# A change to a kernel

A Trainium2 kernel in Tile for eight cores. Each change is traced through the code before it is run; then its result is given, and at the end why.

## The inputs

From the reference program:

~~~python
kernel_name = 'mk_adj_preln_d2_adj_512_a450c2'
def setup_float32(seed: int = 0):
    np.random.seed(seed)
    _w = jnp.asarray
    def _rec_inputs():
        import jax
        import jax.numpy as jnp
        _gk = jax.random.key(0)
        x = -0.0002928 + 1 * jax.random.normal(jax.random.fold_in(_gk, 1), (128, 128, 512), jnp.float32)
        _a = jax.random.bernoulli(jax.random.fold_in(_gk, 2), 0.03125, (128, 128, 128))
        _a = jnp.logical_or(_a, jnp.swapaxes(_a, -1, -2))
        _a = jnp.logical_or(_a, jnp.eye(128, dtype=bool))
        _af = _a.astype(jnp.float32)
        _af = _af * jax.random.uniform(jax.random.fold_in(_gk, 3), (128, 128, 128), jnp.float32, 0.05, 1)
        adj = _af
        _nm = jnp.ones((128, 128), dtype=bool)
        nodemask = jnp.where(_nm, 1.0, 0.0).astype(jnp.float32)
        return x, adj, nodemask
    x, adj, nodemask = _rec_inputs()
    def _L0_gnn_setup():
        import jax, jax.numpy as jnp
        import numpy as np
        B, N, DIN, DOUT, K = (4, 2048, 512, 512, 3)
        key = jax.random.key(0)
        ks = jax.random.split(key, 8)
        X = jax.random.normal(ks[0], (B, N, DIN), dtype=jnp.float32)
        A = jax.random.uniform(ks[1], (B, N, N), dtype=jnp.float32)
        Wv = jax.random.normal(ks[2], (DIN, DOUT), dtype=jnp.float32) * 0.02
        bv = jax.random.normal(ks[3], (DOUT,), dtype=jnp.float32) * 0.02
        aw = jax.random.normal(ks[4], (2 * DOUT, 1), dtype=jnp.float32) * 0.05
        ab = jax.random.normal(ks[5], (1,), dtype=jnp.float32) * 0.05
        Wk = jax.random.normal(ks[6], (K, DIN, DOUT), dtype=jnp.float32) * 0.02
        bk = jax.random.normal(ks[7], (K, DOUT), dtype=jnp.float32) * 0.02
        return {'X': X, 'A': A, 'Wv': Wv, 'bv': bv, 'aw': aw, 'ab': ab, 'Wk': Wk, 'bk': bk}
    _L0_gnn_all = _L0_gnn_setup()
    _L0_gnn_in = {k: v for k, v in _L0_gnn_all.items() if k in ('Wv', 'bv', 'aw', 'ab', 'Wk', 'bk', )}
    del _L0_gnn_all
    def _L1_gnn_setup():
        import jax, jax.numpy as jnp
        import numpy as np
        B, N, IN_DIM, ATT_DIM = (2, 8192, 512, 512)
        key = jax.random.key(0)
        k1, k2, k3, k4 = jax.random.split(key, 4)
        X = jax.random.normal(k1, (B, N, IN_DIM), dtype=jnp.float32)
        adj = jax.random.uniform(k2, (B, N, N), dtype=jnp.float32)
        mask = jnp.ones((B, N), dtype=jnp.float32)
        Wqk = jax.random.normal(k3, (IN_DIM, 2 * ATT_DIM), dtype=jnp.float32) / np.sqrt(IN_DIM)
        Wv = jax.random.normal(k4, (IN_DIM, IN_DIM), dtype=jnp.float32) / np.sqrt(IN_DIM)
        return {'X': X, 'adj': adj, 'mask': mask, 'Wqk': Wqk, 'Wv': Wv}
    _L1_gnn_all = _L1_gnn_setup()
    _L1_gnn_in = {k: v for k, v in _L1_gnn_all.items() if k in ('Wqk', 'Wv', )}
    del _L1_gnn_all
    return {
        "x": x,
        "adj": adj,
        "nodemask": nodemask,
        "L0_gnn_Wv": _L0_gnn_in["Wv"],
        "L0_gnn_bv": _L0_gnn_in["bv"],
        "L0_gnn_aw": _L0_gnn_in["aw"],
        "L0_gnn_ab": _L0_gnn_in["ab"],
        "L0_gnn_Wk": _L0_gnn_in["Wk"],
        "L0_gnn_bk": _L0_gnn_in["bk"],
        "L1_gnn_Wqk": _L1_gnn_in["Wqk"],
        "L1_gnn_Wv": _L1_gnn_in["Wv"],
    }
def setup_inputs():
    return {k: jnp.asarray(v).astype(jnp.bfloat16) for k, v in setup_float32(0).items()}
~~~

## The kernel

This version passes the check below.

~~~python
from contextlib import ExitStack
from concourse import bass, mybir
from concourse.libnrt import ArmIdentity, PhysicalAddress, get_dma_mask_from_physical
from concourse.masks import make_identity
BF = mybir.dt.bfloat16
F32 = mybir.dt.float32
ALU = mybir.AluOpType
ACT = mybir.ActivationFunctionType
AX = mybir.AxisListType
ET = mybir.EngineType
NB = 16
D = 512
KC = D // 128
LN_EPS = 1e-5
INV_SCALE = 1.0 / (512.0 ** 0.5)
GROUPS = [(0, 2), (2, 4), (6, 4), (10, 4), (14, 2)]
WAVES = [(0, 2), (2, 2), (4, 2), (6, 2), (8, 2), (10, 2), (12, 2), (14, 1), (15, 1)]
DRAM_WAVES = 4
def input_shard_spec():
    c = ("core_a", "core_b", "hbm")
    return {
        "x": (c, None, None),
        "adj": (c, None, None),
        "nodemask": (c, None),
    }
def _phys_by_logical():
    phys = {}
    for k in range(512):
        a = ArmIdentity(k, n=512)
        phys[(a.node_id_4, a.logical)] = a.pa.phys
    return phys
class St:
    pass
def kernel(tc, ins, outs):
    nc = tc.nc
    x_d, adj_d, mask_d = ins["x"], ins["adj"], ins["nodemask"]
    out_d = outs[0]
    NG = len(GROUPS)
    with ExitStack() as es:
        def pool(name, bufs, **kw):
            return es.enter_context(tc.tile_pool(name=name, bufs=bufs, **kw))
        const = pool("const", 1)
        work = pool("work", 2)
        accp = pool("acc", 4, space=bass.MemoryType.PSUM)
        trp = pool("trp", 2, space=bass.MemoryType.PSUM)
        smp = pool("smp", 2, space=bass.MemoryType.PSUM)
        dpool = pool("dland", 1, space=bass.MemoryType.DRAM)
        recv = [const.tile([128, 7, n, D], BF, name=f"recv{i}") if i >= DRAM_WAVES else
                dpool.tile([7, n, 128, D], BF, name=f"recv{i}") for i, (s, n) in enumerate(WAVES)]
        cc = es.enter_context(tc.collective(
            replica_groups=[list(range(8))], shared_outs=[r[:] for r in recv], sems=len(WAVES)))
        xt = const.tile([128, NB, D], BF, name="xt")
        adj = const.tile([128, NB, 128], BF, name="adj")
        adjm = const.tile([128, NB, 128], BF, name="adjm")
        maskr = const.tile([4, NG, 128], BF, name="maskr")
        wk = [const.tile([128, KC, D], BF, name=f"wk{i}") for i in range(3)]
        wv0 = const.tile([128, KC, D], BF, name="wv0")
        wqk = const.tile([128, KC, 2 * D], BF, name="wqk")
        wv1 = const.tile([128, KC, D], BF, name="wv1")
        rows = const.tile([12, 128], BF, name="rows")
        bk = const.tile([128, 3, D], BF, name="bk")
        abt = const.tile([128, 1], BF, name="abt")
        wview = lambda w: w.rearrange("(k p) c -> p k c", p=128)
        bview = lambda t, a, b: t[a:b, :, :].rearrange("b i d -> i b d")
        ident = const.tile([128, 128], BF, name="ident")
        make_identity(nc, ident[:])
        mhalf = const.tile([128, 4], F32, name="mhalf")
        nc.gpsimd.memset(mhalf[:], -0.5)
        identf = const.tile([128, 128], F32, name="identf")
        nc.gpsimd.tensor_copy(identf[:], ident[:])
        nc.sync.dma_start(out=xt[:, 0, :], in_=x_d[0, :, :])
        nc.scalar.dma_start(out=wv0[:], in_=wview(ins["L0_gnn_Wv"][:, :]))
        nc.sync.dma_start(out=xt[:, 1, :], in_=x_d[1, :, :])
        nc.scalar.dma_start(out=rows[0:8, :], in_=ins["L0_gnn_aw"][:, :].rearrange("(r c) o -> r (c o)", c=128))
        nc.sync.dma_start(out=rows[8:12, :], in_=ins["L0_gnn_bv"][:].rearrange("(r c) -> r c", c=128))
        nc.sync.dma_start(out=wk[2][:], in_=wview(ins["L0_gnn_Wk"][2, :, :]))
        nc.sync.dma_start(out=abt[:], in_=ins["L0_gnn_ab"][:].partition_broadcast(128))
        nc.sync.dma_start(out=adj[:, 0:6, :], in_=bview(adj_d, 0, 6))
        nc.sync.dma_start(out=wk[1][:], in_=wview(ins["L0_gnn_Wk"][1, :, :]))
        nc.sync.dma_start(out=wqk[:], in_=wview(ins["L1_gnn_Wqk"][:, :]))
        nc.sync.dma_start(out=wk[0][:], in_=wview(ins["L0_gnn_Wk"][0, :, :]))
        nc.sync.dma_start(out=xt[:, 2:6, :], in_=bview(x_d, 2, 6))
        nc.sync.dma_start(out=bk[:], in_=ins["L0_gnn_bk"][:, :].partition_broadcast(128))
        nc.sync.dma_start(out=adjm[:], in_=mask_d[:, :].partition_broadcast(128))
        for g, (s, n) in enumerate(GROUPS):
            nc.sync.dma_start(out=maskr[0:n, g, :], in_=mask_d[s:s + n, :])
        nc.sync.dma_start(out=wv1[:], in_=wview(ins["L1_gnn_Wv"][:, :]))
        nc.sync.dma_start(out=xt[:, 6:10, :], in_=bview(x_d, 6, 10))
        nc.sync.dma_start(out=adj[:, 6:, :], in_=bview(adj_d, 6, NB))
        nc.sync.dma_start(out=xt[:, 10:NB, :], in_=bview(x_d, 10, NB))
        awbv = const.tile([128, 12], BF, name="awbv")
        u = const.tile([128, KC, 2], BF, name="u")
        c0 = const.tile([128, 2], F32, name="c0")
        bsum = const.tile([128, D], F32, name="bsum")
        M = const.tile([128, KC, D], BF, name="M")
        def transpose_w(wt, cofs, dst):
            for half in range(2):
                p = trp.tile([128, 2, KC, 128], BF, name="tr")
                for ci in range(2):
                    cch = half * 2 + ci
                    for k in range(KC):
                        nc.tensor.transpose(p[:, ci, k, :], wt[:, k, cofs + cch * 128:cofs + (cch + 1) * 128], ident[:])
                nc.scalar.copy(dst[:, half * 2:half * 2 + 2, :], p[:].rearrange("p a k c -> p a (k c)"))
        def prep_u1():
            pt = trp.tile([128, 1024], BF, name="tr")
            nc.tensor.transpose(pt[:, 0:12], rows[:, :], ident[0:12, 0:12])
            nc.vector.tensor_copy(awbv[:], pt[:, 0:12])
            wvT = work.tile([128, KC, D], BF, name="ahT")
            transpose_w(wv0, 0, wvT)
            bvb = work.tile([128, KC, 128], BF, name="ez")
            nc.vector.tensor_copy(bvb[:], awbv[:, 8:12].unsqueeze(2).to_broadcast([128, KC, 128]))
            return wvT, bvb
        def prep_u2(wvT, bvb):
            awr = awbv[:, 0:8].rearrange("p (t k) -> p k t", t=2)
            pu = smp.tile([128, D], F32, name="sm")
            for k in range(KC):
                for c in range(KC):
                    nc.tensor.matmul(pu[:, 2 * k:2 * k + 2], lhsT=wvT[:, c, k * 128:(k + 1) * 128], rhs=awr[:, c, :],
                                     start=(c == 0), stop=(c == KC - 1))
            nc.vector.tensor_copy(u[:].rearrange("p k t -> p (k t)"), pu[:, 0:8])
            pc = smp.tile([128, D], F32, name="sm")
            for t in range(2):
                for c in range(KC):
                    nc.tensor.matmul(pc[:, 0:1], lhsT=bvb[:, c, :], rhs=awbv[:, t * 4 + c:t * 4 + c + 1],
                                     start=(t == 0 and c == 0), stop=(t == 1 and c == KC - 1))
            nc.vector.tensor_tensor(c0[:, 0:1], pc[:, 0:1], abt[:], ALU.add)
            nc.vector.tensor_scalar(c0[:, 1:2], c0[:, 0:1], 0.2, None, ALU.mult)
        def prep_M1():
            wqT = work.tile([128, KC, D], BF, name="bhT")
            wkT = work.tile([128, KC, D], BF, name="bhT")
            transpose_w(wqk, 0, wqT)
            transpose_w(wqk, D, wkT)
            return wqT, wkT
        def prep_M2(wqT, wkT):
            for k in range(KC):
                p = accp.tile([128, D], F32, name="acc")
                for a in range(KC):
                    nc.tensor.matmul(p[:], lhsT=wqT[:, a, k * 128:(k + 1) * 128], rhs=wkT[:, a, :],
                                     start=(a == 0), stop=(a == KC - 1))
                nc.scalar.copy(M[:, k, :], p[:])
        bs = lambda b: slice(b * 128, (b + 1) * 128)
        def ln(xin, name):
            n = len(xin)
            mv = work.tile([128, 4, 2], F32, name=name + "mv")
            for b in range(n):
                st = work.tile([128, 6], F32, name=name + "st", bufs=4)
                nc.vector.bn_stats(st[:], xin[b])
                nc.vector.bn_aggr(mv[:, b, :], st[:])
            rstd = work.tile([128, 4], F32, name=name + "rs")
            nc.vector.tensor_scalar(rstd[:, 0:n], mv[:, 0:n, 1], LN_EPS, None, ALU.add)
            nc.gpsimd.tensor_tensor(rstd[:, 0:n], rstd[:, 0:n], mhalf[:, 0:n], ALU.pow)
            hs = []
            for b in range(n):
                h = work.tile([128, D], BF, name=name + "h", bufs=4)
                nc.vector.tensor_scalar(h[:], xin[b], mv[:, b, 0:1], rstd[:, b:b + 1], ALU.subtract, ALU.mult)
                hs.append(h)
            return hs
        def tr(hs, name):
            hT = work.tile([128, KC, 4 * 128], BF, name=name + "hT")
            for b2 in range(len(hs) // 2):
                p = trp.tile([128, 2, KC, 128], BF, name="tr")
                for bi in range(2):
                    for k in range(KC):
                        nc.tensor.transpose(p[:, bi, k, :], hs[2 * b2 + bi][:, k * 128:(k + 1) * 128], ident[:])
                nc.scalar.activation(
                    hT[:, :, b2 * 256:(b2 + 1) * 256].rearrange("p k (b i) -> p b k i", b=2), p[:], ACT.Relu)
            return hT
        G = [St() for _ in range(NG)]
        for g, (s, n) in enumerate(GROUPS):
            G[g].s, G[g].n = s, n
            G[g].x = [xt[:, s + b, :] for b in range(n)]
            G[g].x1, G[g].xb, G[g].y, G[g].z = [], [], [], []
        def l0_ln(g):
            G[g].h = ln(G[g].x, "a")
        def l0_tr(g):
            G[g].hT = tr(G[g].h, "a")
        def l0_xb(g):
            q = G[g]
            for b in range(q.n):
                xb = work.tile([128, D], F32, name="xb", bufs=4)
                nc.gpsimd.tensor_tensor(xb[:], q.x[b], bsum[:], ALU.add)
                q.xb.append(xb)
        def l0_s(g):
            q = G[g]
            n = q.n
            ps = smp.tile([128, D], F32, name="sm")
            for b in range(n):
                for k in range(KC):
                    nc.tensor.matmul(ps[:, 2 * b:2 * b + 2], lhsT=q.hT[:, k, bs(b)], rhs=u[:, k, :],
                                     start=(k == 0), stop=(k == KC - 1))
            sT = work.tile([128, 4, 2, 128], BF, name="s")
            nc.vector.tensor_copy(sT[:, 0:n, :, :], ps[:, 0:2 * n].rearrange("p (b t) -> p b t", t=2).unsqueeze(3)
                                  .to_broadcast([128, n, 2, 128]))
            q.sT = sT
        def l0_pre(g):
            q = G[g]
            n = q.n
            pre = smp.tile([128, 4, 128], F32, name="sm")
            for b in range(n):
                nc.tensor.matmul(pre[:, b, :], lhsT=q.sT[:, b, 0, :], rhs=ident[:], start=True, stop=False)
                nc.tensor.matmul(pre[:, b, :], lhsT=ident[:], rhs=q.sT[:, b, 1, :], start=False, stop=True)
            ez = work.tile([128, 4, 128], BF, name="ez")
            nc.scalar.activation(ez[:, 0:n, :], pre[:, 0:n, :], ACT.Exp, bias=c0[:, 0:1])
            ez2 = work.tile([128, 4, 128], BF, name="ez2")
            nc.scalar.activation(ez2[:, 0:n, :], pre[:, 0:n, :], ACT.Exp, bias=c0[:, 1:2], scale=0.2)
            al = work.tile([128, 4, 128], BF, name="al")
            nc.vector.tensor_tensor(ez[:, 0:n, :], ez[:, 0:n, :], ez2[:, 0:n, :], ALU.max)
            nc.vector.tensor_tensor(al[:, 0:n, :], ez[:, 0:n, :], adj[:, q.s:q.s + n, :], ALU.mult)
            rs = work.tile([128, 4], F32, name="rs")
            nc.vector.tensor_reduce(rs[:, 0:n], al[:, 0:n, :], AX.X, ALU.add)
            nc.vector.tensor_scalar(rs[:, 0:n], rs[:, 0:n], 1e-12, None, ALU.add)
            nc.vector.reciprocal(rs[:, 0:n], rs[:, 0:n])
            T = work.tile([128, 4, 128], BF, name="T")
            for b in range(n):
                nc.vector.tensor_scalar(T[:, b, :], al[:, b, :], rs[:, b:b + 1], None, ALU.mult)
            q.T = T
        def l0_TT(g):
            q = G[g]
            ptt = trp.tile([128, 8, 128], BF, name="tr")
            for b in range(q.n):
                nc.tensor.transpose(ptt[:, b, :], q.T[:, b, :], ident[:])
            q.TT = work.tile([128, 4, 128], BF, name="TT")
            nc.scalar.copy(q.TT[:, 0:q.n, :], ptt[:, 0:q.n, :])
        def l0_Y(g, b):
            q = G[g]
            p = accp.tile([128, D], F32, name="acc")
            for k in range(KC):
                nc.tensor.matmul(p[:], lhsT=q.hT[:, k, bs(b)], rhs=wk[2][:, k, :], start=(k == 0), stop=(k == KC - 1))
            y = work.tile([128, D], BF, name="y", bufs=4)
            nc.scalar.copy(y[:], p[:])
            q.y.append(y)
        def l0_Z(g, b):
            q = G[g]
            p = accp.tile([128, D], F32, name="acc")
            for k in range(KC):
                nc.tensor.matmul(p[:], lhsT=q.hT[:, k, bs(b)], rhs=wk[1][:, k, :], start=(k == 0), stop=False)
            nc.tensor.matmul(p[:], lhsT=q.TT[:, b, :], rhs=q.y[b][:], start=False, stop=True)
            z = work.tile([128, D], BF, name="z", bufs=4)
            nc.scalar.copy(z[:], p[:])
            q.z.append(z)
        def l0_H(g, b):
            q = G[g]
            p = accp.tile([128, D], F32, name="acc")
            for k in range(KC):
                nc.tensor.matmul(p[:], lhsT=q.hT[:, k, bs(b)], rhs=wk[0][:, k, :], start=(k == 0), stop=False)
            nc.tensor.matmul(p[:], lhsT=q.TT[:, b, :], rhs=q.z[b][:], start=False, stop=True)
            t = work.tile([128, D], BF, name="t", bufs=3)
            nc.vector.tensor_tensor(t[:], p[:], q.xb[b][:], ALU.add)
            x1 = work.tile([128, D], BF, name="x1", bufs=8)
            nc.vector.tensor_tensor(x1[:], t[:], q.x[b], ALU.max)
            q.x1.append(x1)
        def l1_ln(g):
            G[g].h2 = ln([t[:] for t in G[g].x1], "b")
        def l1_tr(g):
            G[g].h2T = tr(G[g].h2, "b")
        def l1_G(g):
            q = G[g]
            w = q.n * 128
            per = D // w
            q.GT = work.tile([128, KC, 512], BF, name="GT")
            for e0 in range(0, KC, per):
                p = accp.tile([128, per, w], F32, name="acc")
                for e in range(per):
                    for k in range(KC):
                        nc.tensor.matmul(p[:, e, :], lhsT=M[:, k, (e0 + e) * 128:(e0 + e + 1) * 128], rhs=q.h2T[:, k, 0:w],
                                         start=(k == 0), stop=(k == KC - 1))
                nc.scalar.copy(q.GT[:, e0:e0 + per, 0:w], p[:])
        def l1_S(g):
            q = G[g]
            n = q.n
            pS = smp.tile([128, 4, 128], F32, name="sm")
            for b in range(n):
                for e in range(KC):
                    nc.tensor.matmul(pS[:, b, :], lhsT=q.GT[:, e, bs(b)], rhs=q.h2T[:, e, bs(b)],
                                     start=(e == 0), stop=(e == KC - 1))
            sm = work.tile([128, 4, 128], F32, name="sm_")
            nc.vector.tensor_tensor(sm[:, 0:n, :], pS[:, 0:n, :], adjm[:, q.s:q.s + n, :], ALU.mult)
            q.w = work.tile([128, 4], F32, name="w")
            nc.vector.tensor_reduce(q.w[:, 0:n], sm[:, 0:n, :], AX.X, ALU.add)
        def l1_pw(g):
            q = G[g]
            n = q.n
            pw = smp.tile([128, D], F32, name="sm")
            nc.tensor.transpose(pw[0:n, 0:128], q.w[:, 0:n], identf[:])
            wr = work.tile([4, 128], F32, name="wr")
            nc.vector.scalar_tensor_tensor(wr[0:n, :], pw[0:n, 0:128], INV_SCALE, maskr[0:n, g, :], ALU.mult, ALU.mult)
            mx = work.tile([4, 4], F32, name="mx")
            nc.vector.tensor_reduce(mx[0:n, 0:1], wr[0:n, :], AX.X, ALU.max, negate=True)
            er = work.tile([4, 128], F32, name="er")
            nc.scalar.activation(er[0:n, :], wr[0:n, :], ACT.Exp, bias=mx[0:n, 0:1], accum_out=mx[0:n, 1:2])
            nc.vector.reciprocal(mx[0:n, 2:3], mx[0:n, 1:2])
            nc.vector.tensor_scalar(er[0:n, :], er[0:n, :], mx[0:n, 2:3], None, ALU.mult)
            q.er = er
        def l1_pp(g):
            q = G[g]
            n = q.n
            pp = smp.tile([128, D], F32, name="sm")
            nc.tensor.transpose(pp[:, 0:n], q.er[0:n, :], identf[0:n, 0:n])
            q.p = work.tile([128, 4], F32, name="p")
            nc.vector.tensor_copy(q.p[:, 0:n], pp[:, 0:n])
        def l1_v_mm(g, b):
            q = G[g]
            p = accp.tile([128, D], F32, name="acc")
            for k in range(KC):
                nc.tensor.matmul(p[:], lhsT=q.h2T[:, k, bs(b)], rhs=wv1[:, k, :], start=(k == 0), stop=(k == KC - 1))
            return p
        def l1_v_out(g, b, p):
            q = G[g]
            nc.vector.scalar_tensor_tensor(q.x[b], p[:], q.p[:, b:b + 1], q.x1[b][:], ALU.mult, ALU.add)
            done = q.s + b + 1
            for wv, (s0, n) in enumerate(WAVES):
                if s0 + n == done:
                    send(wv)
        phys_of = _phys_by_logical()
        out_v = out_d[:, :, :].rearrange("(r b) i d -> i r b d", r=8)
        out_f = out_d[:, :, :].rearrange("(r b) i d -> r (b i d)", r=8)
        def send(wv):
            s0, n = WAVES[wv]
            sem = cc.sems[wv]
            sv = xt[:, s0:s0 + n, :]
            for arm in tc.SwitchCoreId([ET.Pool, ET.SP]):
                rank = arm.logical % 8
                if rank == 0:
                    if wv == 0:
                        cc.wait_entry_barrier(synchronizes=[r[:] for r in recv])
                    inc = 0
                    for r in range(1, 8):
                        inc += bin(get_dma_mask_from_physical(phys_of[(arm.node_id_4, arm.logical + r)], arm.pa.phys)).count("1")
                    nc.sync.dma_start(out=out_v[:, 0, s0:s0 + n, :], in_=sv)
                    cc.wait_inc(sem, inc, acquire=[recv[wv][:]])
                    if wv < DRAM_WAVES:
                        nc.sync.dma_start(out=out_f[1:8, s0 * 128 * D:(s0 + n) * 128 * D],
                                          in_=recv[wv][:].rearrange("r b i d -> r (b i d)"))
                    else:
                        for b in range(n):
                            nc.sync.dma_start(out=out_v[:, 1:8, s0 + b, :], in_=recv[wv][:, :, b, :])
                else:
                    tgt = phys_of[(arm.node_id_4, arm.logical - rank)]
                    pa = PhysicalAddress.from_phys(tgt, node_id=arm.node_id_4)
                    dst = (recv[wv][rank - 1, :, :, :].rearrange("b i d -> i b d") if wv < DRAM_WAVES
                           else recv[wv][:, rank - 1, :, :])
                    cc.remote_dma(dst, sv, remote_sem=sem, pid=pa.pnc, routing_id=pa.rid,
                                  dma_engine_mask=get_dma_mask_from_physical(arm.pa.phys, tgt))
        def prep_pool():
            nc.gpsimd.tensor_tensor(bsum[:], bk[:, 0, :], bk[:, 1, :], ALU.add)
            nc.gpsimd.tensor_tensor(bsum[:], bsum[:], bk[:, 2, :], ALU.add)
        def prep_adjm(g):
            q = G[g]
            sl = slice(q.s, q.s + q.n)
            nc.gpsimd.tensor_tensor(adjm[:, sl, :], adj[:, sl, :], adjm[:, sl, :], ALU.mult)
        with tc.manual_schedule(engines={ET.PE}):
            l0_ln(0)
            up = prep_u1()
            l0_tr(0)
            prep_u2(*up)
            l0_s(0)
            prep_pool()
            mt = None
            for g in range(NG + 1):
                q = G[g] if g < NG else None
                p1 = g - 1 if g >= 1 else None
                nx = g + 1 if g + 1 < NG else None
                if q:
                    if g == 0:
                        l0_Y(g, 0)
                        l0_pre(g)
                        l0_xb(g)
                        for b in range(1, q.n):
                            l0_Y(g, b)
                        mt = prep_M1()
                    else:
                        for b in range(q.n):
                            l0_Y(g, b)
                if p1 is not None:
                    l1_tr(p1)
                if q:
                    l0_TT(g)
                    for b in range(q.n):
                        l0_Z(g, b)
                if nx is not None:
                    l0_ln(nx)
                if g == 0:
                    prep_M2(*mt)
                    prep_adjm(0)
                if p1 is not None:
                    l1_G(p1)
                if q:
                    for b in range(q.n // 2):
                        l0_H(g, b)
                if p1 is not None:
                    l1_S(p1)
                if q:
                    for b in range(q.n // 2, q.n):
                        l0_H(g, b)
                if p1 is not None:
                    l1_pw(p1)
                if nx is not None:
                    l0_tr(nx)
                    l0_xb(nx)
                    prep_adjm(nx)
                vps = []
                if p1 is not None:
                    n1 = G[p1].n
                    for b in range(n1 // 2):
                        vps.append(l1_v_mm(p1, b))
                    if nx is not None:
                        l0_s(nx)
                    l1_pp(p1)
                    for b in range(n1 // 2):
                        l1_v_out(p1, b, vps[b])
                    if q:
                        l1_ln(g)
                    for b in range(n1 // 2, n1):
                        l1_v_out(p1, b, l1_v_mm(p1, b))
                    if nx is not None:
                        l0_pre(nx)
                else:
                    l1_ln(g)
                    l0_s(nx)
                    l0_pre(nx)
~~~

## The check

Each version is built for the chip and then run in the instruction-level simulator with its race detector on. The run must end, and the outputs must be finite and agree with the reference within bounds. A version can fail by a data race, a semaphore race, a deadlock, NaN or inf, wrong values, a read of memory that it has not written, or a refusal by the build. The simulator fills memory that was never written with NaN and refuses most reads of bytes that still belong to an earlier tile. Tile gives a tile its slot at its first write; tiles of one tag take their slots in the order in which the code first writes them, while other ready work may be reordered; a deadlock over slots is found when the kernel is built.

## Change 1, to the kernel above

~~~diff
--- before.py
+++ after.py
@@ -13,9 +13,10 @@
 KC = D // 128
 LN_EPS = 1e-5
 INV_SCALE = 1.0 / (512.0 ** 0.5)
-GROUPS = [(0, 2), (2, 4), (6, 4), (10, 4), (14, 2)]
-WAVES = [(0, 2), (2, 2), (4, 2), (6, 2), (8, 2), (10, 2), (12, 2), (14, 1), (15, 1)]
-DRAM_WAVES = 4
+GROUPS = [(2 * i, 2) for i in range(8)]
+WAVES = [(0, 2), (2, 2), (4, 2), (6, 2), (8, 2), (10, 2), (12, 1), (13, 1), (14, 1), (15, 1)]
+DRAM_WAVES = 2
+GN = 2
 def input_shard_spec():
     c = ("core_a", "core_b", "hbm")
     return {
@@ -52,7 +53,7 @@
         xt = const.tile([128, NB, D], BF, name="xt")
         adj = const.tile([128, NB, 128], BF, name="adj")
         adjm = const.tile([128, NB, 128], BF, name="adjm")
-        maskr = const.tile([4, NG, 128], BF, name="maskr")
+        maskr = const.tile([GN, NG, 128], BF, name="maskr")
         wk = [const.tile([128, KC, D], BF, name=f"wk{i}") for i in range(3)]
         wv0 = const.tile([128, KC, D], BF, name="wv0")
         wqk = const.tile([128, KC, 2 * D], BF, name="wqk")
@@ -139,31 +140,32 @@
                                      start=(a == 0), stop=(a == KC - 1))
                 nc.scalar.copy(M[:, k, :], p[:])
         bs = lambda b: slice(b * 128, (b + 1) * 128)
-        def ln(xin, name):
-            n = len(xin)
-            mv = work.tile([128, 4, 2], F32, name=name + "mv")
-            for b in range(n):
-                st = work.tile([128, 6], F32, name=name + "st", bufs=4)
-                nc.vector.bn_stats(st[:], xin[b])
-                nc.vector.bn_aggr(mv[:, b, :], st[:])
-            rstd = work.tile([128, 4], F32, name=name + "rs")
-            nc.vector.tensor_scalar(rstd[:, 0:n], mv[:, 0:n, 1], LN_EPS, None, ALU.add)
-            nc.gpsimd.tensor_tensor(rstd[:, 0:n], rstd[:, 0:n], mhalf[:, 0:n], ALU.pow)
+        def ln_stats(q, b, xin, name):
+            if b == 0:
+                q.mv = work.tile([128, GN, 2], F32, name=name + "mv")
+            st = work.tile([128, 6], F32, name=name + "st", bufs=4)
+            nc.vector.bn_stats(st[:], xin)
+            nc.vector.bn_aggr(q.mv[:, b, :], st[:])
+        def ln_rstd(q, name):
+            n = q.n
+            q.rstd = work.tile([128, GN], F32, name=name + "rs")
+            nc.vector.tensor_scalar(q.rstd[:, 0:n], q.mv[:, 0:n, 1], LN_EPS, None, ALU.add)
+            nc.gpsimd.tensor_tensor(q.rstd[:, 0:n], q.rstd[:, 0:n], mhalf[:, 0:n], ALU.pow)
+        def ln_norm(q, xin, name):
             hs = []
-            for b in range(n):
+            for b in range(q.n):
                 h = work.tile([128, D], BF, name=name + "h", bufs=4)
-                nc.vector.tensor_scalar(h[:], xin[b], mv[:, b, 0:1], rstd[:, b:b + 1], ALU.subtract, ALU.mult)
+                nc.vector.tensor_scalar(h[:], xin[b], q.mv[:, b, 0:1], q.rstd[:, b:b + 1], ALU.subtract, ALU.mult)
                 hs.append(h)
             return hs
         def tr(hs, name):
-            hT = work.tile([128, KC, 4 * 128], BF, name=name + "hT")
-            for b2 in range(len(hs) // 2):
-                p = trp.tile([128, 2, KC, 128], BF, name="tr")
-                for bi in range(2):
-                    for k in range(KC):
-                        nc.tensor.transpose(p[:, bi, k, :], hs[2 * b2 + bi][:, k * 128:(k + 1) * 128], ident[:])
-                nc.scalar.activation(
-                    hT[:, :, b2 * 256:(b2 + 1) * 256].rearrange("p k (b i) -> p b k i", b=2), p[:], ACT.Relu)
+            n = len(hs)
+            hT = work.tile([128, KC, GN * 128], BF, name=name + "hT")
+            p = trp.tile([128, 2, KC, 128], BF, name="tr")
+            for b in range(n):
+                for k in range(KC):
+                    nc.tensor.transpose(p[:, b, k, :], hs[b][:, k * 128:(k + 1) * 128], ident[:])
+                nc.scalar.activation(hT[:, :, b * 128:(b + 1) * 128], p[:, b, :, :], ACT.Relu)
             return hT
         G = [St() for _ in range(NG)]
         for g, (s, n) in enumerate(GROUPS):
@@ -171,7 +173,11 @@
             G[g].x = [xt[:, s + b, :] for b in range(n)]
             G[g].x1, G[g].xb, G[g].y, G[g].z = [], [], [], []
         def l0_ln(g):
-            G[g].h = ln(G[g].x, "a")
+            q = G[g]
+            for b in range(q.n):
+                ln_stats(q, b, q.x[b], "a")
+            ln_rstd(q, "a")
+            q.h = ln_norm(q, q.x, "a")
         def l0_tr(g):
             G[g].hT = tr(G[g].h, "a")
         def l0_xb(g):
@@ -188,29 +194,28 @@
                 for k in range(KC):
                     nc.tensor.matmul(ps[:, 2 * b:2 * b + 2], lhsT=q.hT[:, k, bs(b)], rhs=u[:, k, :],
                                      start=(k == 0), stop=(k == KC - 1))
-            sT = work.tile([128, 4, 2, 128], BF, name="s")
-            nc.vector.tensor_copy(sT[:, 0:n, :, :], ps[:, 0:2 * n].rearrange("p (b t) -> p b t", t=2).unsqueeze(3)
-                                  .to_broadcast([128, n, 2, 128]))
+            sT = work.tile([128, GN, 2], BF, name="s")
+            nc.vector.tensor_copy(sT[:, 0:n, :], ps[:, 0:2 * n].rearrange("p (b t) -> p b t", t=2))
             q.sT = sT
         def l0_pre(g):
             q = G[g]
             n = q.n
-            pre = smp.tile([128, 4, 128], F32, name="sm")
+            pre = smp.tile([128, GN, 128], F32, name="sm")
             for b in range(n):
-                nc.tensor.matmul(pre[:, b, :], lhsT=q.sT[:, b, 0, :], rhs=ident[:], start=True, stop=False)
-                nc.tensor.matmul(pre[:, b, :], lhsT=ident[:], rhs=q.sT[:, b, 1, :], start=False, stop=True)
-            ez = work.tile([128, 4, 128], BF, name="ez")
+                nc.tensor.matmul(pre[:, b, :], lhsT=q.sT[:, b, 0:1].to_broadcast([128, 128]), rhs=ident[:], start=True, stop=False)
+                nc.tensor.matmul(pre[:, b, :], lhsT=ident[:], rhs=q.sT[:, b, 1:2].to_broadcast([128, 128]), start=False, stop=True)
+            ez = work.tile([128, GN, 128], BF, name="ez")
             nc.scalar.activation(ez[:, 0:n, :], pre[:, 0:n, :], ACT.Exp, bias=c0[:, 0:1])
-            ez2 = work.tile([128, 4, 128], BF, name="ez2")
+            ez2 = work.tile([128, GN, 128], BF, name="ez2")
             nc.scalar.activation(ez2[:, 0:n, :], pre[:, 0:n, :], ACT.Exp, bias=c0[:, 1:2], scale=0.2)
-            al = work.tile([128, 4, 128], BF, name="al")
+            al = work.tile([128, GN, 128], BF, name="al")
             nc.vector.tensor_tensor(ez[:, 0:n, :], ez[:, 0:n, :], ez2[:, 0:n, :], ALU.max)
             nc.vector.tensor_tensor(al[:, 0:n, :], ez[:, 0:n, :], adj[:, q.s:q.s + n, :], ALU.mult)
-            rs = work.tile([128, 4], F32, name="rs")
+            rs = work.tile([128, GN], F32, name="rs")
             nc.vector.tensor_reduce(rs[:, 0:n], al[:, 0:n, :], AX.X, ALU.add)
             nc.vector.tensor_scalar(rs[:, 0:n], rs[:, 0:n], 1e-12, None, ALU.add)
             nc.vector.reciprocal(rs[:, 0:n], rs[:, 0:n])
-            T = work.tile([128, 4, 128], BF, name="T")
+            T = work.tile([128, GN, 128], BF, name="T")
             for b in range(n):
                 nc.vector.tensor_scalar(T[:, b, :], al[:, b, :], rs[:, b:b + 1], None, ALU.mult)
             q.T = T
@@ -219,7 +224,7 @@
             ptt = trp.tile([128, 8, 128], BF, name="tr")
             for b in range(q.n):
                 nc.tensor.transpose(ptt[:, b, :], q.T[:, b, :], ident[:])
-            q.TT = work.tile([128, 4, 128], BF, name="TT")
+            q.TT = work.tile([128, GN, 128], BF, name="TT")
             nc.scalar.copy(q.TT[:, 0:q.n, :], ptt[:, 0:q.n, :])
         def l0_Y(g, b):
             q = G[g]
@@ -246,18 +251,21 @@
             nc.tensor.matmul(p[:], lhsT=q.TT[:, b, :], rhs=q.z[b][:], start=False, stop=True)
             t = work.tile([128, D], BF, name="t", bufs=3)
             nc.vector.tensor_tensor(t[:], p[:], q.xb[b][:], ALU.add)
-            x1 = work.tile([128, D], BF, name="x1", bufs=8)
+            x1 = work.tile([128, D], BF, name="x1", bufs=6)
             nc.vector.tensor_tensor(x1[:], t[:], q.x[b], ALU.max)
             q.x1.append(x1)
-        def l1_ln(g):
-            G[g].h2 = ln([t[:] for t in G[g].x1], "b")
+            ln_stats(q, b, x1[:], "b")
+            if b == q.n - 1:
+                ln_rstd(q, "b")
+        def l1_norm(g):
+            G[g].h2 = ln_norm(G[g], [t[:] for t in G[g].x1], "b")
         def l1_tr(g):
             G[g].h2T = tr(G[g].h2, "b")
         def l1_G(g):
             q = G[g]
             w = q.n * 128
             per = D // w
-            q.GT = work.tile([128, KC, 512], BF, name="GT")
+            q.GT = work.tile([128, KC, GN * 128], BF, name="GT")
             for e0 in range(0, KC, per):
                 p = accp.tile([128, per, w], F32, name="acc")
                 for e in range(per):
@@ -268,25 +276,25 @@
         def l1_S(g):
             q = G[g]
             n = q.n
-            pS = smp.tile([128, 4, 128], F32, name="sm")
+            pS = smp.tile([128, GN, 128], F32, name="sm")
             for b in range(n):
                 for e in range(KC):
                     nc.tensor.matmul(pS[:, b, :], lhsT=q.GT[:, e, bs(b)], rhs=q.h2T[:, e, bs(b)],
                                      start=(e == 0), stop=(e == KC - 1))
-            sm = work.tile([128, 4, 128], F32, name="sm_")
+            sm = work.tile([128, GN, 128], F32, name="sm_")
             nc.vector.tensor_tensor(sm[:, 0:n, :], pS[:, 0:n, :], adjm[:, q.s:q.s + n, :], ALU.mult)
-            q.w = work.tile([128, 4], F32, name="w")
+            q.w = work.tile([128, GN], F32, name="w")
             nc.vector.tensor_reduce(q.w[:, 0:n], sm[:, 0:n, :], AX.X, ALU.add)
         def l1_pw(g):
             q = G[g]
             n = q.n
             pw = smp.tile([128, D], F32, name="sm")
             nc.tensor.transpose(pw[0:n, 0:128], q.w[:, 0:n], identf[:])
-            wr = work.tile([4, 128], F32, name="wr")
+            wr = work.tile([GN, 128], F32, name="wr")
             nc.vector.scalar_tensor_tensor(wr[0:n, :], pw[0:n, 0:128], INV_SCALE, maskr[0:n, g, :], ALU.mult, ALU.mult)
-            mx = work.tile([4, 4], F32, name="mx")
+            mx = work.tile([GN, 4], F32, name="mx")
             nc.vector.tensor_reduce(mx[0:n, 0:1], wr[0:n, :], AX.X, ALU.max, negate=True)
-            er = work.tile([4, 128], F32, name="er")
+            er = work.tile([GN, 128], F32, name="er")
             nc.scalar.activation(er[0:n, :], wr[0:n, :], ACT.Exp, bias=mx[0:n, 0:1], accum_out=mx[0:n, 1:2])
             nc.vector.reciprocal(mx[0:n, 2:3], mx[0:n, 1:2])
             nc.vector.tensor_scalar(er[0:n, :], er[0:n, :], mx[0:n, 2:3], None, ALU.mult)
@@ -296,7 +304,7 @@
             n = q.n
             pp = smp.tile([128, D], F32, name="sm")
             nc.tensor.transpose(pp[:, 0:n], q.er[0:n, :], identf[0:n, 0:n])
-            q.p = work.tile([128, 4], F32, name="p")
+            q.p = work.tile([128, GN], F32, name="p")
             nc.vector.tensor_copy(q.p[:, 0:n], pp[:, 0:n])
         def l1_v_mm(g, b):
             q = G[g]
@@ -307,9 +315,10 @@
         def l1_v_out(g, b, p):
             q = G[g]
             nc.vector.scalar_tensor_tensor(q.x[b], p[:], q.p[:, b:b + 1], q.x1[b][:], ALU.mult, ALU.add)
-            done = q.s + b + 1
+        def sends(g):
+            lo, hi = G[g].s, G[g].s + G[g].n
             for wv, (s0, n) in enumerate(WAVES):
-                if s0 + n == done:
+                if lo < s0 + n <= hi:
                     send(wv)
         phys_of = _phys_by_logical()
         out_v = out_d[:, :, :].rearrange("(r b) i d -> i r b d", r=8)
@@ -348,73 +357,82 @@
             q = G[g]
             sl = slice(q.s, q.s + q.n)
             nc.gpsimd.tensor_tensor(adjm[:, sl, :], adj[:, sl, :], adjm[:, sl, :], ALU.mult)
+        def v_pair(g, b):
+            l1_v_out(g, b, l1_v_mm(g, b))
         with tc.manual_schedule(engines={ET.PE}):
             l0_ln(0)
             up = prep_u1()
             l0_tr(0)
             prep_u2(*up)
+            l0_Y(0, 0)
             l0_s(0)
+            l0_Y(0, 1)
+            l0_pre(0)
             prep_pool()
-            mt = None
-            for g in range(NG + 1):
-                q = G[g] if g < NG else None
-                p1 = g - 1 if g >= 1 else None
+            l0_ln(1)
+            l0_xb(0)
+            mt = prep_M1()
+            prep_adjm(0)
+            l0_tr(1)
+            l0_TT(0)
+            l0_Z(0, 0)
+            l0_Z(0, 1)
+            l0_s(1)
+            l0_H(0, 0)
+            l0_H(0, 1)
+            l0_pre(1)
+            l1_norm(0)
+            l0_xb(1)
+            prep_adjm(1)
+            prep_M2(*mt)
+            for g in range(1, NG):
+                p1 = g - 1
                 nx = g + 1 if g + 1 < NG else None
-                if q:
-                    if g == 0:
-                        l0_Y(g, 0)
-                        l0_pre(g)
-                        l0_xb(g)
-                        for b in range(1, q.n):
-                            l0_Y(g, b)
-                        mt = prep_M1()
-                    else:
-                        for b in range(q.n):
-                            l0_Y(g, b)
-                if p1 is not None:
-                    l1_tr(p1)
-                if q:
-                    l0_TT(g)
-                    for b in range(q.n):
-                        l0_Z(g, b)
+                l0_Y(g, 0)
+                l0_Y(g, 1)
+                l0_TT(g)
+                l1_tr(p1)
+                l0_Z(g, 0)
                 if nx is not None:
                     l0_ln(nx)
-                if g == 0:
-                    prep_M2(*mt)
-                    prep_adjm(0)
-                if p1 is not None:
                     l1_G(p1)
-                if q:
-                    for b in range(q.n // 2):
-                        l0_H(g, b)
-                if p1 is not None:
+                    l0_Z(g, 1)
                     l1_S(p1)
-                if q:
-                    for b in range(q.n // 2, q.n):
-                        l0_H(g, b)
-                if p1 is not None:
+                    l0_tr(nx)
+                    l0_H(g, 0)
                     l1_pw(p1)
-                if nx is not None:
-                    l0_tr(nx)
+                    l0_s(nx)
+                    l0_H(g, 1)
+                    l0_pre(nx)
+                    l1_norm(g)
                     l0_xb(nx)
                     prep_adjm(nx)
-                vps = []
-                if p1 is not None:
-                    n1 = G[p1].n
-                    for b in range(n1 // 2):
-                        vps.append(l1_v_mm(p1, b))
-                    if nx is not None:
-                        l0_s(nx)
+                    v0 = l1_v_mm(p1, 0)
                     l1_pp(p1)
-                    for b in range(n1 // 2):
-                        l1_v_out(p1, b, vps[b])
-                    if q:
-                        l1_ln(g)
-                    for b in range(n1 // 2, n1):
-                        l1_v_out(p1, b, l1_v_mm(p1, b))
-                    if nx is not None:
-                        l0_pre(nx)
+                    l1_v_out(p1, 0, v0)
+                    v_pair(p1, 1)
+                    sends(p1)
                 else:
-                    l1_ln(g)
-                    l0_s(nx)
-                    l0_pre(nx)
+                    l0_Z(g, 1)
+                    l0_H(g, 0)
+                    l0_H(g, 1)
+                    l1_G(p1)
+                    l1_norm(g)
+                    v0 = l1_v_mm(p1, 0)
+                    l1_S(p1)
+                    l1_tr(g)
+                    v1 = l1_v_mm(p1, 1)
+                    l1_pw(p1)
+                    l1_G(g)
+                    l1_pp(p1)
+                    l1_v_out(p1, 0, v0)
+                    l1_v_out(p1, 1, v1)
+                    sends(p1)
+                    l1_S(g)
+                    v0 = l1_v_mm(g, 0)
+                    l1_pw(g)
+                    v1 = l1_v_mm(g, 1)
+                    l1_pp(g)
+                    l1_v_out(g, 0, v0)
+                    l1_v_out(g, 1, v1)
+                    sends(g)
~~~

### Trace

1. The diff, in order.
- Constants: `GROUPS` becomes eight pairs. `WAVES` becomes ten entries, so `sems=len(WAVES)` goes from 9 to 10. `DRAM_WAVES` goes from 4 to 2, which moves receive buffers into SBUF. `GN = 2` is new.
- `maskr`: shape `[GN, NG, 128]`, with NG now 8.
- `ln` is split into `ln_stats`, `ln_rstd` and `ln_norm`, with state in `q.mv` and `q.rstd`.
- `tr`: one `"tr"` PSUM tile per group and one Relu per block.
- `l0_s`/`l0_pre`: `sT` shrinks to `[128, GN, 2]`, and the matmul operands broadcast it.
- Work tiles shrink from 4 blocks to `GN`; `x1` goes from 8 buffers to 6; the statistics of `x1` move into `l0_H`.
- `sends(g)` replaces the send inside `l1_v_out`.
- The main PE order is rewritten.

2. Is the state of the split norm written before use? `l0_ln(g)` runs `ln_stats` for b=0,1, then `ln_rstd`, then `ln_norm`, all on one `q`. `l0_H(g,0)` later creates a new `q.mv` under `"bmv"`, `l0_H(g,1)` fills column 1 and calls `ln_rstd(q, "b")`, and `l1_norm(g)` follows in every path. The first-layer normalisation has already been issued against the old tile objects. `mhalf[:, 0:2]` lies inside its four columns. This closes.

3. Is the broadcast operand legal and right? `q.sT[:, b, 0:1].to_broadcast([128, 128])` is an SBUF operand with partition dim 128 and a free step of 0. As lhsT it gives out[i,j] = s0[j] through the identity; as rhs with lhsT=ident it gives s1[i]. These are the values the copied `[128, n, 2, 128]` tile gave. The Trainium skill's TensorE page puts the fast-weight-load column step in a range from -1,023 to 1,024, which includes 0. Each block's pair of matmuls finishes before the next block's `start=True`, so clearing the bank's written-bits loses no open sum. Values close.

4. PSUM slots. `accp` 4 + `trp` 2 + `smp` 2 tiles fill 8 banks; `p[128,2,4,128]` in bf16 is 2048 bytes, one bank. In `l1_G`, w=256 and per=2, giving `[128,2,256]` F32, also 2048 bytes. The last trip is the tightest: `v0` and `v1` of `p1` are held while `l1_G(g)` needs two more acc tiles, making four. The G tiles are evacuated by `nc.scalar.copy`, and `l1_v_out(p1, ...)` frees the others before the final `v0`. No cycle appears.

5. SBUF slots in order. In the prologue `wvT` and hT(0) take the two `"ahT"` slots. hT(1) takes the slot of `wvT`, whose last reader is `prep_u2`, issued earlier. In trip g=1, `l0_tr(2)` needs hT(0), last read in `l0_H(0,1)`, earlier on PE. `"bhT"` holds `wqT` and `wkT` until `prep_M2`, which precedes the first `l1_tr(0)`. The last trip holds h2T(6) and h2T(7), two slots, and GT likewise. Live `x1` peaks at four (p1 and g) against six. `bvb` releases its `"ez"` slot in `prep_u2`. `y`, `z` and `xb` have four slots for pairs. No slot deadlock follows.

6. Sends. `lo < s0 + n <= hi` for group 0 (0,2) matches wave 0; group 6 (12,14) matches waves 6 and 7; group 7 matches 8 and 9. Each wave is sent once, after both `l1_v_out` calls have written xt. Each wave has its own semaphore, and wave 0 still runs the entry barrier first. The DRAM branch serves waves 0 and 1, matching the `recv` allocation. This closes.

7. Does SBUF still hold everything? Waves 2 to 9 cover blocks 4 to 15, 12 blocks at 7·512·2 = 7168 bytes: 86016, against 57344 before.
- Other `const` bytes: xt 16384, adj and adjm 8192, maskr 2048, wk 12288, wv0 4096, wqk 8192, wv1 4096, rows 256, bk 3072, ident 256, identf 512, bsum 2048, M 4096. With five small tiles at 32 each (abt, mhalf, awbv, u, c0; 160) that is 65696. Const totals 151712.
- `work`: ahT 8192 (wvT keeps it at 4096 each), bhT 8192, ez 2048 (bvb keeps 1024 each), ah and bh 8192, xb 8192, y 4096, z 4096, t 3072, x1 6144, GT 4096, sm_ 2048, ez2, al, T and TT 4096, wr and er 2048. Small tiles: mv 128, st 256, LN rs 128, s 64, rs 64, w 64, mx 64, p 64, together 832. Work totals 65344.

8. Total: 151712 + 65344 = 217056 bytes per partition. The Trainium skill's SBUF page gives 224 KiB active less 16 KiB descriptor scratch, about 208 KiB, or 212992 bytes. The overrun is 4064 bytes. By the same count the earlier kernel needs about 204000 bytes, which fits. The small-tile padding counted is under 1 KiB, so it does not decide the result. The `x1` cut returned 2048 bytes and the group shrinkage about 14 KiB, against 28672 added for `recv`.

9. Weighing. Slot order, values, sends and PSUM groups hold. The remaining fault is the space total, met at build time on every schedule, before any run. The margin is small and the limit is quoted as approximate, so a pass remains possible if the scratch reservation is smaller. The forecast is a refusal for lack of SBUF space.

Verdict before the run: the build refuses it (chance of passing: 30 in 100).

### Result

The version was refused by the build.

~~~text
ValueError: Not enough space for pool "work" with 63.8125 kb per partition, max_allocated=0 in MemoryType.SB. There was 59.6875 kb per partition left
Pool allocated at kernel.py:54
~~~

## Trying a fix

Steps 7 and 8 found this. "work" needs 63.8125 kb, exactly the 65344 bytes of step 7; 59.6875 kb was left, so 4224 bytes are missing. `wvT` alone keeps "ahT" at 4096 a slot, and `bvb` keeps "ez" at 1024; larger tags can hold both.

~~~diff
--- before.py
+++ after.py
@@ -107,7 +107,7 @@
             nc.tensor.transpose(pt[:, 0:12], rows[:, :], ident[0:12, 0:12])
             nc.vector.tensor_copy(awbv[:], pt[:, 0:12])
-            wvT = work.tile([128, KC, D], BF, name="ahT")
+            wvT = work.tile([128, KC, D], BF, name="bhT")
             transpose_w(wv0, 0, wvT)
-            bvb = work.tile([128, KC, 128], BF, name="ez")
+            bvb = work.tile([128, KC, 128], BF, name="z", bufs=4)
             nc.vector.tensor_copy(bvb[:], awbv[:, 8:12].unsqueeze(2).to_broadcast([128, KC, 128]))
             return wvT, bvb
~~~

"ahT" gives back 4096 bytes and "ez" 1024, so "work" falls to 58.8125 kb, below 59.6875 kb, with `DRAM_WAVES` kept at 2. `wkT` now reuses the slot of `wvT`, and a later `z` that of `bvb`; `prep_u2` reads both earlier on PE, so no slot cycle arises. What remains is a fault that the refusal hid, in the broadcast operands, the ten semaphores or the new order. Chance of passing: 80 in 100.

The patched version passed the check.

The run confirms that both moves together give enough space and that their slot reuse builds and runs; it was not made on a chip. Neither move frees enough alone. The patch cures the fault and leaves 896 bytes. It gives up separate slots: `wkT` now waits for `prep_u2` to read `wvT`. The moved tiles add no bytes where they go: `wqT` and `wkT` already need "bhT" slots of 4096 bytes, and `z` needs slots of 1024.

## Why change 1 failed

The deciding rule is the builder's per-partition SBUF limit, shown by the message; the Trainium skill's SBUF page gives about 208 KiB usable. `const` is allocated first, so `work` meets what is left. Before the change `DRAM_WAVES = 4` kept all but 8 of the 16 receive blocks out of SBUF, and the total stayed near 204000 bytes.

On a chip. The build refuses this version, so no program exists and nothing reaches a chip.

The trace in hindsight. Steps 7 and 8 decided it and reached the real cause. Step 7's 86016 for `recv` recounts, and so does step 8's "about 204000" for the earlier kernel (203936).

One number in step 8 is false: "The overrun is 4064 bytes". By the message it is 65344 − 61120 = 4224. The 160 bytes between them lie in the `const` total or in the limit; the message does not say which.

Step 9's doubt, "a pass remains possible if the scratch reservation is smaller", is settled against. The refusal did not test steps 2 to 6. The patched version keeps their lines except the two tags, and its pass supports them. Only the slots that step 5 gives `wvT` and `bvb` are no longer those of the code: The two "ahT" slots now hold only `hT` tiles, first `hT(0)` and `hT(1)`.

To carry over. When a change moves receive buffers between DRAM and SBUF by a threshold such as `DRAM_WAVES`, recount the blocks on the SBUF side in bytes and set them against what shrinking the work tiles returns. A tag's slots shrink only when its largest tile does, so look for a prologue tile such as `wvT` that still holds it up.
